# A change to a kernel

A Trainium2 kernel in raw Bass. Each change is traced through the code before it is run; then its result is given, and at the end why.

## The inputs

The reference program's inputs, by name, type and shape:

~~~text
r_uid: int32 [1024]
r_mid: int32 [1024]
r_cat: int32 [1024]
r_historical_mid: int32 [1024, 200]
r_historical_cat: int32 [1024, 200]
r_mask: int32 [1024, 200]
L0_rec_user_table: float32 [100000, 64]
L0_rec_mat_table: float32 [1000000, 64]
L0_rec_cat_table: float32 [1000, 64]
L0_rec_lau_w1: float32 [512, 256]
L0_rec_lau_b1: float32 [256]
L0_rec_lau_w2: float32 [256, 128]
L0_rec_lau_b2: float32 [128]
L0_rec_lau_w3: float32 [128, 1]
L0_rec_lau_b3: float32 [1]
L0_rec_bn0_g: float32 [448]
L0_rec_bn0_b: float32 [448]
L0_rec_mlp_w1: float32 [448, 512]
L0_rec_mlp_b1: float32 [512]
L0_rec_bn1_g: float32 [512]
L0_rec_bn1_b: float32 [512]
L0_rec_mlp_w2: float32 [512, 256]
L0_rec_mlp_b2: float32 [256]
L0_rec_bn2_g: float32 [256]
L0_rec_bn2_b: float32 [256]
L0_rec_mlp_w3: float32 [256, 2]
L0_rec_mlp_b3: float32 [2]
~~~

## The kernel

This version passes the check below.

~~~python
from contextlib import ExitStack
import concourse.bass as bass
from concourse import mybir
F32 = mybir.dt.float32
I32 = mybir.dt.int32
F16 = mybir.dt.float16
BF16 = mybir.dt.bfloat16
ALU = mybir.AluOpType
ACT = mybir.ActivationFunctionType
AX = mybir.AxisListType
P = 128
B, T, E = 1024, 200, 64
F = 2 * E
GB = 16
U = P // GB
J = T // U
G = B // GB
RING = 4
NP = 2 * T
H1, H2 = 256, 128
C1 = H1 // P
WR = 4
PAIRS = GB // 2
K = 12
QUAD = 4
QUADS = [(j, min(QUAD, K - j)) for j in range(0, K, QUAD)]
CAT_AT = {1 + n: (j // QUAD, j, min(2, K - j)) for n, j in enumerate(range(0, K, 2))}
QUAD_AT = {2 * i: i for i in range(len(QUADS))}
PLAIN = [(j, min(QUAD, J - j)) for j in range(K, J, QUAD)]
TR_AT = {4: [QUADS[0], PLAIN[0]], 5: [QUADS[1], PLAIN[1]], 6: PLAIN[2:], 7: QUADS[2:]}
TR_ORDER = [chunk for q in sorted(TR_AT) for chunk in TR_AT[q]]
NCH = len(TR_ORDER)
BT = B // P
M1, M2, NO = 512, 256, 2
DX = 7 * E
EPS = 1e-5
NCAT = 1000
NC = -(-NCAT // P)
BIG = 2.0 ** 31
HALF = 512
def build(nc, ins, out):
    with ExitStack() as ctx:
        def sb(name, shape, dt=F32):
            return ctx.enter_context(nc.sbuf_tensor(name, shape, dt))
        def sem(name):
            return ctx.enter_context(nc.semaphore(name))
        w = {k[len("L0_rec_"):]: v for k, v in ins.items() if k.startswith("L0_rec_")}
        idx = sb("idx", [P, RING, 2, J], I32)
        hist = [sb(f"hist{s}", [P, J, F]) for s in range(RING)]
        histT = sb("histT", [P, 2, GB, T])
        h1T = sb("h1T", [P, 2, C1, NP])
        h2f = sb("h2f", [P, 2, NP])
        h2T = sb("h2T", [P, 2, 2, GB * T], F16)
        onehot = sb("onehot", [P, 2, NC, QUAD * P], BF16)
        catrow = sb("catrow", [P, QUAD * P], F16)
        catf = sb("catf", [P, K], F16)
        table = sb("table", [P, NC, 3, E], BF16)
        catid = sb("catid", [P, NC])
        cati = sb("cati", [P, NC], I32)
        identh = sb("identh", [P, P], F16)
        weff = sb("weff", [P, WR, 2, H1])
        wsum = sb("wsum", [P, J, 2, GB])
        xT = sb("xT", [P, 4, B])
        cbT = sb("cbT", [P, C1, B])
        cur_s = sb("cur_s", [P, RING, GB])
        cb_s = sb("cb_s", [P, RING, C1, GB])
        valid = sb("valid", [P, G, J])
        off = sb("off", [P, G, J])
        mraw = off[:, :, :].bitcast(I32)
        maskf = sb("maskf", [P, G, J])
        wmean = sb("wmean", [P, G, J])
        w1 = sb("w1", [P, 4, H1])
        wac = sb("wac", [P, H1])
        wbc = sb("wbc", [P, H1])
        w2 = sb("w2", [P, C1, H2])
        w2h = sb("w2h", [P, C1, H2])
        w3 = sb("w3", [P, 1])
        w3p = sb("w3p", [P, 3], BF16)
        w3r = sb("w3r", [P, 1])
        w3h = sb("w3h", [P, P])
        vec = sb("vec", [P, 8])
        b1v, b2v, b3v = vec[:, 0:2], vec[:, 2:3], vec[:, 3:4]
        b2f, b3f = vec[:, 4:5], vec[:, 5:6]
        onesP = sb("onesP", [P, P])
        neg1 = sb("neg1", [1, 1])
        ident = sb("ident", [P, P])
        same = sb("same", [P, P])
        blk = sb("blk", [P, GB])
        cidx = sb("cidx", [P, 3, BT], I32)
        cnt = sb("cnt", [P, G])
        rcnt = sb("rcnt", [P, G])
        s3 = sb("s3", [P, J])
        sc = sb("sc", [P, J])
        gm = sb("gm", [1, GB])
        scm = sb("scm", [P, J])
        ex = sb("ex", [P, J])
        pr = sb("pr", [P, J])
        mx = sb("mx", [P, 1])
        gmx = sb("gmx", [1, P])
        nmx = sb("nmx", [P, 1])
        rs = sb("rs", [P, 1])
        rden = sb("rden", [P, 1])
        w3m = sb("w3m", [P, M2 // P, NO])
        gb0 = sb("gb0", [P, 2, 4])
        gb1 = sb("gb1", [P, 3, M1 // P])
        gb2 = sb("gb2", [P, 3, M2 // P])
        b3m = sb("b3m", [P, NO])
        st = sb("st", [P, 4, 2, 6])
        mv = sb("mv", [P, 4, 2])
        bs = sb("bs", [P, 7, 4])
        outs = sb("outs", [P, BT, NO])
        h2w = h2T[:, :, :, :].rearrange("p s a n -> p (s a n)").bitcast(F32)
        W0 = GB * T
        curg = h2w[:, W0:W0 + BT * F].rearrange("p (k f) -> p k f", k=BT)
        userg = h2w[:, W0 + BT * F:W0 + BT * (F + E)].rearrange("p (k f) -> p k f", k=BT)
        tabf = histT[:, 1, :, :].rearrange("p b n -> p (b n)")[:, 0:NC * E].rearrange("p (c e) -> p c e", c=NC)
        mlpw = onehot[:, :, :, :].rearrange("p a c n -> p (a c n)").bitcast(F32)
        w1m = mlpw[:, 0:4 * M1].rearrange("p (c n) -> p c n", c=4)
        w2m = mlpw[:, 4 * M1:4 * M1 + (M1 // P) * M2].rearrange("p (c n) -> p c n", n=M2)
        y1 = h2w[:, 0:4 * B].rearrange("p (c n) -> p c n", c=4)
        y2 = histT[:, :, :, :].rearrange("p a b n -> p (a b n)")[:, 0:2 * B].rearrange("p (c n) -> p c n", c=2)
        ps = [ctx.enter_context(nc.psum_tensor(f"ps{i}", [P, 512], F32)) for i in range(8)]
        l1_ps = ps[0:2]
        l2_ps = ps[2]
        tr_ps = ps[3:5]
        row_ps = ps[6]
        cat_ps = ps[7]
        s_ps = ps[5][:, 0:3 * J]
        nmx_ps = ps[5][:, 80:81]
        den_ps = ps[5][:, 81:82]
        sum_ps = ps[5][:, 96:128]
        mx_ps = ps[5][0:1, P:2 * P]
        gathered = [sem(f"gathered{s}") for s in range(RING)]
        idx_ready = [sem(f"idx_ready{s}") for s in range(RING)]
        hist_free = sem("hist_free")
        gather_begun = sem("gather_begun")
        load_begun = sem("load_begun")
        weights_ready = sem("weights_ready")
        mlp_ready = sem("mlp_ready")
        mask_ready = sem("mask_ready")
        table_ready = sem("table_ready")
        cidx_ready = sem("cidx_ready")
        cur_ready = sem("cur_ready")
        consts0 = sem("consts0")
        consts = sem("consts")
        setup_dve = sem("setup_dve")
        setup_pe = sem("setup_pe")
        tr_done = sem("tr_done")
        tr_out = sem("tr_out")
        catf_ready = sem("catf_ready")
        row_done = sem("row_done")
        row_out = sem("row_out")
        onehot_ready = sem("onehot_ready")
        cat_done = sem("cat_done")
        cat_out = sem("cat_out")
        cur_out = sem("cur_out")
        weff_ready = sem("weff_ready")
        l1_done = sem("l1_done")
        h1_ready = sem("h1_ready")
        l2_done = sem("l2_done")
        h2_ready = sem("h2_ready")
        h2_split = sem("h2_split")
        l3_done = sem("l3_done")
        parts_added = sem("parts_added")
        biased = sem("biased")
        masked = sem("masked")
        mx_ready = sem("mx_ready")
        mxt_done = sem("mxt_done")
        gm_ready = sem("gm_ready")
        gmx_ready = sem("gmx_ready")
        nmx_done = sem("nmx_done")
        nmx_ready = sem("nmx_ready")
        exp_done = sem("exp_done")
        den_done = sem("den_done")
        rden_ready = sem("rden_ready")
        pr_ready = sem("pr_ready")
        wsum_ready = sem("wsum_ready")
        sums_out = sem("sums_out")
        bn_dve = sem("bn_dve")
        mlp_pe = sem("mlp_pe")
        mlp_act = sem("mlp_act")
        out_ready = sem("out_ready")
        var_ready = sem("var_ready")
        root_ready = sem("root_ready")
        stored = sem("stored")
        setup_dve_chain = sem("dve_chain")
        mid_v = ins["r_historical_mid"].rearrange("b (u j) -> (b u) j", u=U)
        cat_v = ins["r_historical_cat"].rearrange("b (u j) -> (b u) j", u=U)
        mask_v = ins["r_mask"].rearrange("(g b) (u j) -> (b u) g j", g=G, u=U)
        def columns(half, q):
            return half.rearrange("p (j b u) -> p b j u", j=J, u=U)[:, 2 * q:2 * q + 2, :, :]
        NCAT2 = len(CAT_AT)
        NG = 2 * J - K
        NWD = 6
        NMD = 15
        block = ctx.enter_context(nc.Block())
        @block.sync
        def _(sp):
            for k, n in enumerate(("r_mid", "r_cat", "r_uid")):
                sp.dma_start(cidx[:, k, :], ins[n].rearrange("(p k) -> p k", k=BT)).then_inc(cidx_ready, 16)
            for s in range(RING):
                sp.dma_start(idx[:, s, 0, :], mid_v[s * P:(s + 1) * P, :]).then_inc(idx_ready[s], 16)
                sp.dma_start(idx[:, s, 1, :], cat_v[s * P:(s + 1) * P, :]).then_inc(idx_ready[s], 16)
            sp.dma_start(w1[:, :, :], w["lau_w1"].rearrange("(c p) n -> p c n", p=P)).then_inc(weights_ready, 16)
            sp.dma_start(w2[:, :, :], w["lau_w2"].rearrange("(c p) n -> p c n", p=P)).then_inc(weights_ready, 16)
            sp.dma_start(w3[:, :], w["lau_w3"]).then_inc(weights_ready, 16)
            sp.dma_start(b1v, w["lau_b1"].rearrange("(c p) -> p c", p=P), allow_slow_non_contiguous=True).then_inc(weights_ready, 16)
            sp.dma_start(b2v, w["lau_b2"].rearrange("(p a) -> p a", a=1)).then_inc(weights_ready, 16)
            sp.dma_start(b3v, w["lau_b3"].rearrange("(a n) -> a n", a=1).broadcast_to([P, 1])).then_inc(weights_ready, 16)
            full = NCAT // P * P
            sp.dma_start(tabf[:, 0:NC - 1, :], w["cat_table"][0:full, :].rearrange("(c p) e -> p c e", p=P)).then_inc(table_ready, 16)
            sp.dma_start(tabf[0:NCAT - full, NC - 1, :], w["cat_table"][full:NCAT, :]).then_inc(table_ready, 16)
            sp.dma_start(mraw, mask_v).then_inc(mask_ready, 16)
            sp.dma_start(w3m[:, :, :], w["mlp_w3"].rearrange("(c p) n -> p c n", p=P)).then_inc(mlp_ready, 16)
            for k, n in enumerate(("bn0_g", "bn0_b")):
                sp.dma_start(gb0[0:E, k, 0:1], w[n][0:E].rearrange("(p a) -> p a", a=1)).then_inc(mlp_ready, 16)
                sp.dma_start(gb0[:, k, 1:4], w[n][E:DX].rearrange("(c p) -> p c", p=P), allow_slow_non_contiguous=True).then_inc(mlp_ready, 16)
            for k, n in enumerate(("bn1_g", "bn1_b", "mlp_b1")):
                sp.dma_start(gb1[:, k, :], w[n].rearrange("(c p) -> p c", p=P), allow_slow_non_contiguous=True).then_inc(mlp_ready, 16)
            for k, n in enumerate(("bn2_g", "bn2_b", "mlp_b2")):
                sp.dma_start(gb2[:, k, :], w[n].rearrange("(c p) -> p c", p=P), allow_slow_non_contiguous=True).then_inc(mlp_ready, 16)
            sp.dma_start(b3m[:, :], w["mlp_b3"].rearrange("(a n) -> a n", a=1).broadcast_to([P, NO])).then_inc(mlp_ready, 16)
            with sp.Fori(1, G // RING) as it:
                for s in range(RING):
                    sp.wait_ge(gathered[s], it * (NG * 16))
                    sp.sem_inc(load_begun, 1)
                    sp.wait_ge(catf_ready, it * RING + (s - RING + 1))
                    row = it * (RING * P) + s * P
                    sp.dma_start(idx[:, s, 0, :], mid_v[bass.ds(row, P), :]).then_inc(idx_ready[s], 16)
                    sp.dma_start(idx[:, s, 1, :], cat_v[bass.ds(row, P), :]).then_inc(idx_ready[s], 16)
            sp.wait_ge(cat_done, G * NCAT2)
            sp.dma_start(w1m[0:E, 0, :], w["mlp_w1"][0:E, :]).then_inc(mlp_ready, 16)
            sp.dma_start(w1m[:, 1:4, :], w["mlp_w1"][E:DX, :].rearrange("(c p) n -> p c n", p=P)).then_inc(mlp_ready, 16)
            sp.dma_start(w2m[:, :, :], w["mlp_w2"].rearrange("(c p) n -> p c n", p=P)).then_inc(mlp_ready, 16)
            sp.wait_ge(out_ready, 1)
            sp.dma_start(out.rearrange("(p k) n -> p k n", k=BT), outs[:, :, :]).then_inc(stored, 16)
            sp.wait_ge(stored, 16)
        @block.gpsimd
        def _(pool):
            def gather(dst, table, col, done):
                nc.gpsimd.indirect_dma_start(out=dst, out_offset=None, in_=table,
                                             in_offset=bass.IndirectOffsetOnAxis(ap=col, axis=0)).then_inc(done, 16)
            nc.gpsimd.memset(onesP[:, :], 1.0).then_inc(consts0, 1)
            nc.gpsimd.memset(neg1[:, :], -1.0).then_inc(consts0, 1)
            nc.gpsimd.iota(cati[:, :], pattern=[[P, NC]], base=0, channel_multiplier=1).then_inc(consts, 1)
            pool.wait_ge(cidx_ready, 48)
            for k in range(BT):
                gather(curg[:, k, 0:E], w["mat_table"], cidx[:, 0, k:k + 1], cur_ready)
                gather(curg[:, k, E:F], w["cat_table"], cidx[:, 1, k:k + 1], cur_ready)
                gather(userg[:, k, :], w["user_table"], cidx[:, 2, k:k + 1], cur_ready)
            pool.wait_ge(consts0, 2)
            nc.gpsimd.affine_select(out=ident[:, :], in_=onesP[:, :], compare_op=ALU.is_equal, fill=0.0, base=0,
                                    pattern=[[-1, P]], channel_multiplier=1).then_inc(consts0, 1)
            sv = same[:, :].rearrange("p (b u) -> p b u", u=U)
            ov = onesP[:, :].rearrange("p (b u) -> p b u", u=U)
            nc.gpsimd.affine_select(out=sv, in_=ov, compare_op=ALU.is_ge, fill=0.0, base=0,
                                    pattern=[[-U, GB], [0, U]], channel_multiplier=1).then_inc(consts0, 1)
            nc.gpsimd.affine_select(out=blk[:, :], in_=onesP[:, 0:GB], compare_op=ALU.is_ge, fill=0.0, base=0,
                                    pattern=[[-U, GB]], channel_multiplier=1).then_inc(consts0, 1)
            pool.wait_ge(consts0, 5)
            nc.gpsimd.affine_select(out=sv, in_=sv, compare_op=ALU.is_ge, fill=0.0, base=U - 1,
                                    pattern=[[U, GB], [0, U]], channel_multiplier=-1).then_inc(consts, 1)
            nc.gpsimd.affine_select(out=blk[:, :], in_=blk[:, :], compare_op=ALU.is_ge, fill=0.0, base=U - 1,
                                    pattern=[[U, GB]], channel_multiplier=-1).then_inc(consts, 1)
            with pool.Fori(0, G // RING) as it:
                for s in range(RING):
                    pool.wait_ge(idx_ready[s], it * 32 + 32)
                    pool.wait_ge(hist_free, it * RING + (s + 1))
                    pool.sem_inc(gather_begun, 1)
                    for j in range(J):
                        gather(hist[s][:, j, 0:E], w["mat_table"], idx[:, s, 0, j:j + 1], gathered[s])
                        if j >= K:
                            gather(hist[s][:, j, E:F], w["cat_table"], idx[:, s, 1, j:j + 1], gathered[s])
        @block.tensor
        def _(pe):
            mm = nc.tensor.matmul
            pe.sem_inc(hist_free, RING)
            pe.wait_ge(cur_ready, 3 * BT * 16)
            pe.wait_ge(consts0, 5)
            for k in range(BT):
                nc.tensor.transpose(ps[k // 4][:, (k % 4) * P:(k % 4 + 1) * P], curg[:, k, :], ident[:, :])
                t = nc.tensor.transpose(ps[2 + k // 4][0:E, (k % 4) * P:(k % 4 + 1) * P], userg[:, k, :], ident[:, :])
            t.then_inc(setup_pe, 1)
            pe.wait_ge(setup_dve, 1)
            for c in range(C1):
                mm(ps[4][:, 0:1], w2h[:, c, :], onesP[:, 0:1], start=(c == 0), stop=(c == C1 - 1))
            mm(ps[5][:, 0:1], w3h[:, :], onesP[:, 0:1], start=True, stop=True)
            pe.wait_ge(consts, 3)
            mm(ps[5][:, 64:64 + G], same[:, :], cnt[:, :], start=True, stop=True).then_inc(setup_pe, 1)
            pe.wait_ge(setup_dve, 2)
            for c in range(C1):
                for h in range(2):
                    t = mm(ps[2 * c + h][:, :], wac[:, c * P:(c + 1) * P], xT[:, 1, h * HALF:(h + 1) * HALF],
                           start=True, stop=True)
            t.then_inc(setup_pe, 1)
            pe.wait_ge(setup_dve, 3)
            def transpose_chunk(it, s, chunk):
                g = it * RING + s
                k = TR_ORDER.index(chunk)
                n = g * NCH + k
                if k == 0:
                    pe.wait_ge(gathered[s], it * (NG * 16) + NG * 16)
                if not (type(n) is int and n < 2):
                    pe.wait_ge(tr_out, n - 1)
                j0, nj = chunk
                if j0 < K:
                    pe.wait_ge(cat_out, g * NCAT2 + (j0 + nj + 1) // 2)
                for j in range(nj):
                    t = nc.tensor.transpose(tr_ps[(s * NCH + k) % 2][:, j * P:(j + 1) * P], hist[s][:, j0 + j, :], ident[:, :])
                t.then_inc(tr_done, 1)
            def spread_categories(g, i):
                if i == 0:
                    pe.wait_ge(catf_ready, g + 1)
                n = g * len(QUADS) + i
                if not (type(n) is int and n < 1):
                    pe.wait_ge(row_out, n)
                j0, nj = QUADS[i]
                for j in range(nj):
                    t = mm(row_ps[:, j * P:(j + 1) * P], catf[:, j0 + j:j0 + j + 1].broadcast_to([P, P]), identh[:, :],
                           start=True, stop=True)
                t.then_inc(row_done, 1)
            def category_rows(g, s, q):
                i, j0, nj = CAT_AT[q]
                n = g * NCAT2 + j0 // 2
                pe.wait_ge(onehot_ready, g * len(QUADS) + (i + 1))
                if not (type(n) is int and n < 1):
                    pe.wait_ge(cat_out, n)
                slot = (s * len(QUADS) + i) % 2
                for j in range(nj):
                    col = (j0 + j - i * QUAD) * P
                    for c in range(NC):
                        t = mm(cat_ps[:, j * 3 * E:(j + 1) * 3 * E], onehot[:, slot, c, col:col + P],
                               table[:, c, :, :].rearrange("p s e -> p (s e)"), start=(c == 0), stop=(c == NC - 1))
                t.then_inc(cat_done, 1)
            def layer2(n, q):
                pe.wait_ge(h1_ready, n * 2 + 2)
                if not (type(n) is int and n < 1):
                    pe.wait_ge(h2_ready, n)
                for c in range(C1):
                    t = mm(l2_ps[:, 0:NP], w2h[:, c, :], h1T[:, q % 2, c, :], start=(c == 0), stop=(c == C1 - 1))
                t.then_inc(l2_done, 1)
            def scores(b, bs_):
                pe.wait_ge(h2_split, b * PAIRS + PAIRS)
                if not (type(b) is int and b < 1):
                    pe.wait_ge(sums_out, b)
                for j in range(J):
                    for part in range(2):
                        t = mm(s_ps[:, 3 * j:3 * j + 3], h2T[:, bs_ % 2, part, j * P:(j + 1) * P], w3p[:, :],
                               start=(part == 0), stop=(part == 1))
                t.then_inc(l3_done, 1)
            def step(it, s, tr, main, back):
                g = it * RING + s
                for q in range(PAIRS):
                    if tr and q in QUAD_AT:
                        spread_categories(g, QUAD_AT[q])
                    if main:
                        n = (g - 1) * PAIRS + q
                        if q == 0:
                            pe.wait_ge(tr_out, g * NCH)
                        pe.wait_ge(weff_ready, n + 1)
                        for c in range(C1):
                            if not (type(n) is int and n < 1):
                                pe.wait_ge(h1_ready, n * 2 + (c - 1))
                            for r in range(2):
                                t = mm(l1_ps[c][:, r * T:(r + 1) * T], weff[:, q % WR, r, c * P:(c + 1) * P],
                                       histT[:, (s + 1) % 2, 2 * q + r, :], start=True, stop=True)
                            t.then_inc(l1_done, 1)
                    if tr and q == PAIRS - 1:
                        for chunk in TR_AT[q]:
                            transpose_chunk(it, s, chunk)
                    if q == 0 and back:
                        layer2((g - 1) * PAIRS - 1, PAIRS - 1)
                    if q > 0 and main:
                        layer2((g - 1) * PAIRS + q - 1, q - 1)
                    if back and q == 2:
                        pe.wait_ge(mx_ready, g - 1)
                        nc.tensor.transpose(mx_ps, mx[:, :], ident[:, :]).then_inc(mxt_done, 1)
                    if back and q == 3:
                        pe.wait_ge(gmx_ready, g - 1)
                        mm(nmx_ps, gmx[0:1, :], neg1[:, :], start=True, stop=True).then_inc(nmx_done, 1)
                    if back and q == 4:
                        pe.wait_ge(exp_done, g - 1)
                        mm(den_ps, same[:, :], rs[:, :], start=True, stop=True).then_inc(den_done, 1)
                    if back and q == 5:
                        pe.wait_ge(wsum_ready, g - 1)
                        for j in range(J):
                            t = mm(sum_ps, hist[(s + 2) % RING][:, j, :], wsum[:, j, :, :].rearrange("p k b -> p (k b)"),
                                   start=(j == 0), stop=(j == J - 1))
                        t.then_inc(hist_free, 1)
                    if tr and q in CAT_AT:
                        category_rows(g, s, q)
                    if tr and q in TR_AT and q < PAIRS - 1:
                        for chunk in TR_AT[q]:
                            transpose_chunk(it, s, chunk)
                    if back and q == 1:
                        scores(g - 2, s)
            for s in range(RING):
                step(0, s, True, s >= 1, s >= 2)
            with pe.Fori(1, G // RING) as it:
                for s in range(RING):
                    step(it, s, True, True, True)
            step(G // RING, 0, False, True, True)
            step(G // RING, 1, False, False, True)
            pe.wait_ge(mlp_ready, NMD * 16)
            pe.wait_ge(bn_dve, 1)
            for c in range(4):
                for h in range(2):
                    for k in range(4):
                        kp = E if k == 0 else P
                        t = mm(ps[2 * c + h][:, :], w1m[0:kp, k, c * P:(c + 1) * P], xT[0:kp, k, h * HALF:(h + 1) * HALF],
                               start=(k == 0), stop=(k == 3))
                    t.then_inc(mlp_pe, 1)
            pe.wait_ge(bn_dve, 2)
            for c in range(2):
                for h in range(2):
                    for k in range(4):
                        t = mm(ps[2 * c + h][:, :], w2m[:, k, c * P:(c + 1) * P], y1[:, k, h * HALF:(h + 1) * HALF],
                               start=(k == 0), stop=(k == 3))
                    t.then_inc(mlp_pe, 1)
            pe.wait_ge(bn_dve, 3)
            yv = y2.rearrange("p c (b k) -> p c k b", k=BT)
            for k in range(BT):
                for c in range(2):
                    t = mm(ps[4][:, k * NO:(k + 1) * NO], yv[:, c, k, :], w3m[:, c, :], start=(c == 0), stop=(c == 1))
            t.then_inc(mlp_pe, 1)
        @block.scalar
        def _(act):
            def step(it, s, tr, main, back):
                g = it * RING + s
                ms = (s - 1) % RING
                for q in range(PAIRS):
                    if tr and q in QUAD_AT:
                        n = g * len(QUADS) + QUAD_AT[q]
                        nj = QUADS[QUAD_AT[q]][1]
                        act.wait_ge(row_done, n + 1)
                        if not (type(n) is int and n < 1):
                            act.wait_ge(onehot_ready, n)
                        nc.scalar.activation(catrow[:, 0:nj * P], row_ps[:, 0:nj * P], ACT.Identity).then_inc(row_out, 1)
                    if main:
                        n = (g - 1) * PAIRS + q
                        if q == 0:
                            act.wait_ge(cur_out, g)
                        if not (type(n) is int and n < 2):
                            act.wait_ge(l2_done, n - 1)
                        for c in range(C1):
                            act.wait_ge(l1_done, n * 2 + (c + 1))
                            for r in range(2):
                                a = nc.scalar.activation(h1T[:, q % 2, c, r * T:(r + 1) * T],
                                                         l1_ps[c][:, r * T:(r + 1) * T], ACT.Tanh,
                                                         bias=cb_s[:, ms, c, 2 * q + r:2 * q + r + 1], scale=0.5)
                            a.then_inc(h1_ready, 1)
                    if q == 0 and back:
                        tanh2((g - 1) * PAIRS - 1, s, PAIRS - 1)
                    if q > 0 and main:
                        if q == 1 and back and not (type(g) is int and g < 3):
                            act.wait_ge(l3_done, g - 2)
                        tanh2((g - 1) * PAIRS + q - 1, s + 1, q - 1)
                    if back and q == 3:
                        act.wait_ge(nmx_ready, g - 1)
                        nc.scalar.activation(ex[:, :], scm[:, :], ACT.Exp, bias=nmx[:, :],
                                             accum_out=rs[:, :]).then_inc(exp_done, 1)
            def tanh2(n, hs, q):
                act.wait_ge(l2_done, n + 1)
                if not (type(n) is int and n < 2):
                    act.wait_ge(h2_split, n - 1)
                nc.scalar.activation(h2f[:, q % 2, :], l2_ps[:, 0:NP], ACT.Tanh, bias=b2f, scale=0.5)
                nc.scalar.activation(columns(h2T[:, hs % 2, 0, :], q), l2_ps[:, 0:NP].rearrange("p (b j u) -> p b j u", b=2, u=U),
                                     ACT.Tanh, bias=b2f, scale=0.5).then_inc(h2_ready, 1)
            act.wait_ge(setup_dve, 3)
            for s in range(RING):
                step(0, s, True, s >= 1, s >= 2)
            with act.Fori(1, G // RING) as it:
                for s in range(RING):
                    step(it, s, True, True, True)
            step(G // RING, 0, False, True, True)
            step(G // RING, 1, False, False, True)
            def root(which, n):
                act.wait_ge(var_ready, which + 1)
                nc.scalar.activation(bs[:, 5, 0:n], bs[:, 4, 0:n], ACT.Sqrt).then_inc(root_ready, 1)
            act.wait_ge(mlp_ready, NMD * 16)
            root(0, 4)
            for c in range(4):
                for h in range(2):
                    act.wait_ge(mlp_pe, 2 * c + h + 1)
                    nc.scalar.activation(y1[:, c, h * HALF:(h + 1) * HALF], ps[2 * c + h][:, :], ACT.Identity,
                                         bias=gb1[:, 2, c:c + 1]).then_inc(mlp_act, 1)
            root(1, 4)
            for c in range(2):
                for h in range(2):
                    act.wait_ge(mlp_pe, 8 + 2 * c + h + 1)
                    nc.scalar.activation(y2[:, c, h * HALF:(h + 1) * HALF], ps[2 * c + h][:, :], ACT.Identity,
                                         bias=gb2[:, 2, c:c + 1]).then_inc(mlp_act, 1)
            root(2, 2)
        @block.vector
        def _(dve):
            v = nc.vector
            chain = [0]
            order = setup_dve_chain
            def link(i):
                chain[0] += 1
                i.then_inc(order, 1)
                dve.wait_ge(order, chain[0])
            link(v.memset(table[:, NC - 1, :, :], 0.0))
            dve.wait_ge(table_ready, 32)
            for c0, c1, kp in ((0, NC - 1, P), (NC - 1, NC, NCAT - (NC - 1) * P)):
                rest = tabf[0:kp, c0:c1, :]
                for part in range(3):
                    link(v.tensor_copy(table[0:kp, c0:c1, part, :], rest))
                    if part < 2:
                        link(v.tensor_tensor(rest, rest, table[0:kp, c0:c1, part, :], ALU.subtract))
            dve.wait_ge(consts0, 5)
            v.tensor_copy(identh[:, :], ident[:, :])
            dve.wait_ge(consts, 1)
            link(v.tensor_copy(catid[:, :], cati[:, :]))
            dve.wait_ge(weights_ready, NWD * 16)
            dve.wait_ge(consts0, 2)
            v.tensor_scalar(w2h[:, :, :], w2[:, :, :], 0.5, None, ALU.mult)
            v.tensor_scalar(w3h[:, :], onesP[:, :], w3[:, 0:1], 0.5, ALU.mult, ALU.mult)
            link(v.tensor_scalar(w3r[:, :], w3[:, :], 0.5, None, ALU.mult))
            for part in range(3):
                link(v.tensor_copy(w3p[:, part:part + 1], w3r[:, :]))
                if part < 2:
                    link(v.tensor_tensor(w3r[:, :], w3r[:, :], w3p[:, part:part + 1], ALU.subtract))
            v.tensor_tensor(wac[:, :], w1[:, 0, :], w1[:, 2, :], ALU.add)
            v.tensor_tensor(wbc[:, :], w1[:, 1, :], w1[:, 2, :], ALU.subtract)
            dve.wait_ge(mask_ready, 16)
            v.tensor_scalar(valid[:, :, :], mraw, 1.0, None, ALU.is_equal)
            link(v.tensor_copy(maskf[:, :, :], mraw))
            v.tensor_scalar(off[:, :, :], valid[:, :, :], -1.0, BIG, ALU.add, ALU.mult)
            v.tensor_reduce(cnt[:, :], maskf[:, :, :], AX.X, ALU.add).then_inc(setup_dve, 1)
            dve.wait_ge(setup_pe, 1)
            for h in range(2):
                xv = xT[:, 1, :].rearrange("p (b k) -> p k b", k=BT)[:, 4 * h:4 * h + 4, :]
                uv = xT[0:E, 0, :].rearrange("p (b k) -> p k b", k=BT)[:, 4 * h:4 * h + 4, :]
                v.tensor_copy(xv, ps[h][:, :].rearrange("p (k b) -> p k b", k=4))
                i = v.tensor_copy(uv, ps[2 + h][0:E, :].rearrange("p (k b) -> p k b", k=4))
            i.then_inc(setup_dve, 1)
            dve.wait_ge(setup_pe, 2)
            link(v.tensor_copy(rcnt[:, :], ps[5][:, 64:64 + G]))
            link(v.reciprocal(rcnt[:, :], rcnt[:, :]))
            v.tensor_tensor(wmean[:, :, :], maskf[:, :, :], rcnt[:, :].unsqueeze(2).broadcast_to([P, G, J]), ALU.mult)
            v.tensor_scalar(b2f, ps[4][:, 0:1], b2v, 0.5, ALU.add, ALU.mult)
            v.tensor_scalar(b3f, ps[5][:, 0:1], b3v, None, ALU.add)
            v.tensor_scalar(vec[:, 6:8], b1v, 0.5, None, ALU.mult).then_inc(order, 1)
            chain[0] += 1
            dve.wait_ge(order, chain[0])
            dve.wait_ge(setup_pe, 3)
            for c in range(C1):
                for h in range(2):
                    i = v.tensor_scalar(cbT[:, c, h * HALF:(h + 1) * HALF], ps[2 * c + h][:, :], 0.5, vec[:, 6 + c:7 + c],
                                        ALU.mult, ALU.add)
            i.then_inc(setup_dve, 1)
            dve.wait_ge(setup_dve, 3)
            two = [(nj + 1) // 2 for _, nj in QUADS]
            CAT_TAIL = {i: sum((two * 2)[len(two) + i - 1:len(two)]) for i in range(2)}
            def effective(n, cs, q):
                if not (type(n) is int and n < WR):
                    dve.wait_ge(l1_done, n * 2 - 2 * (WR - 1))
                for r in range(2):
                    i = v.scalar_tensor_tensor(weff[:, q % WR, r, :], w1[:, 3, :], cur_s[:, cs % RING, 2 * q + r:2 * q + r + 1],
                                               wbc[:, :], ALU.mult, ALU.add)
                i.then_inc(weff_ready, 1)
            def split(n, hs, q):
                dve.wait_ge(h2_ready, n + 1)
                v.tensor_tensor(columns(h2T[:, hs % 2, 1, :], q), h2f[:, q % 2, :].rearrange("p (b j u) -> p b j u", b=2, u=U),
                                columns(h2T[:, hs % 2, 0, :], q), ALU.subtract).then_inc(h2_split, 1)
            def step(it, s, tr, main, back):
                g = it * RING + s
                for q in range(PAIRS):
                    if tr and q == 0:
                        if not type(it) is int:
                            dve.wait_ge(h1_ready, (g - RING + 1) * (2 * PAIRS))
                        v.tensor_scalar(cur_s[:, s, :], xT[:, 1, bass.ds(g * GB, GB)], 1.0, None, ALU.mult)
                        v.tensor_scalar(cb_s[:, s, :, :], cbT[:, :, bass.ds(g * GB, GB)], 1.0, None,
                                        ALU.mult).then_inc(cur_out, 1)
                        if type(it) is int and s == 0:
                            dve.wait_ge(cur_out, 1)
                            effective(0, 0, 0)
                            effective(1, 0, 1)
                    if tr and q == 0:
                        dve.wait_ge(idx_ready[s], it * 32 + 32)
                        if not (type(g) is int and g < 1):
                            dve.wait_ge(row_done, g * len(QUADS))
                        v.tensor_copy(catf[:, :], idx[:, s, 1, 0:K]).then_inc(catf_ready, 1)
                    if main and q < PAIRS - 2:
                        effective((g - 1) * PAIRS + q + 2, s - 1, q + 2)
                    if main and q >= PAIRS - 2 and tr:
                        if q == PAIRS - 2:
                            dve.wait_ge(cur_out, g + 1)
                        effective(g * PAIRS + q - (PAIRS - 2), s, q - (PAIRS - 2))
                    if tr and q in QUAD_AT:
                        i = QUAD_AT[q]
                        n = g * len(QUADS) + i
                        slot, nj = (s * len(QUADS) + i) % 2, QUADS[i][1]
                        dve.wait_ge(row_out, n + 1)
                        if not (type(n) is int and n < 2):
                            dve.wait_ge(cat_done, g * NCAT2 + (2 * (i - 2) + 2 if i >= 2 else -CAT_TAIL[i]))
                        for c in range(NC):
                            h = v.tensor_scalar(onehot[:, slot, c, 0:nj * P], catrow[:, 0:nj * P], catid[:, c:c + 1], None,
                                                ALU.is_equal)
                        h.then_inc(onehot_ready, 1)
                    if back and q == 2:
                        dve.wait_ge(mxt_done, g - 1)
                        v.tensor_reduce(gm[:, :], mx_ps.rearrange("p (b u) -> p b u", u=U), AX.X, ALU.max).then_inc(gm_ready, 1)
                        dve.wait_ge(gm_ready, g - 1)
                        v.tensor_copy(gmx[:, :].rearrange("p (b u) -> p b u", u=U),
                                      gm[:, :].unsqueeze(2).broadcast_to([1, GB, U])).then_inc(gmx_ready, 1)
                    if back and q == 3:
                        dve.wait_ge(nmx_done, g - 1)
                        v.tensor_copy(nmx[:, :], nmx_ps).then_inc(nmx_ready, 1)
                        v.tensor_tensor(wsum[:, :, 1, :],
                                        wmean[:, bass.ds(g - 2, 1), :].rearrange("p a j -> p (a j)").unsqueeze(2).broadcast_to([P, J, GB]),
                                        blk[:, :].unsqueeze(1).broadcast_to([P, J, GB]), ALU.mult)
                    if back and q == 4:
                        dve.wait_ge(den_done, g - 1)
                        v.reciprocal(rden[:, :], den_ps).then_inc(rden_ready, 1)
                        dve.wait_ge(rden_ready, g - 1)
                        v.scalar_tensor_tensor(pr[:, :], ex[:, :], rden[:, 0:1],
                                               maskf[:, bass.ds(g - 2, 1), :].rearrange("p a j -> p (a j)"),
                                               ALU.mult, ALU.mult).then_inc(pr_ready, 1)
                        dve.wait_ge(pr_ready, g - 1)
                        v.tensor_tensor(wsum[:, :, 0, :], pr[:, :].unsqueeze(2).broadcast_to([P, J, GB]),
                                        blk[:, :].unsqueeze(1).broadcast_to([P, J, GB]), ALU.mult).then_inc(wsum_ready, 1)
                    if tr and q in CAT_AT:
                        i, j0, nj = CAT_AT[q]
                        dve.wait_ge(cat_done, g * NCAT2 + (j0 // 2 + 1))
                        if q == 1 and not type(it) is int:
                            dve.wait_ge(hist_free, g + 1)
                        v.tensor_reduce(hist[s][:, j0:j0 + nj, E:F],
                                        cat_ps[:, 0:nj * 3 * E].rearrange("p (j s e) -> p j e s", j=nj, s=3), AX.X,
                                        ALU.add).then_inc(cat_out, 1)
                    if back and q == 5:
                        dve.wait_ge(hist_free, RING + g - 1)
                        v.tensor_scalar(xT[:, 2:4, bass.ds((g - 2) * GB, GB)],
                                        sum_ps.rearrange("p (k b) -> p k b", k=2), 1.0, None, ALU.mult).then_inc(sums_out, 1)
                    for chunk in TR_AT[q] if tr and q in TR_AT else []:
                        k = TR_ORDER.index(chunk)
                        dve.wait_ge(tr_done, g * NCH + (k + 1))
                        if k == 0 and not (type(g) is int and g < 2):
                            dve.wait_ge(l1_done, (g - 1) * (2 * PAIRS))
                        j0, nj = chunk
                        dst = histT[:, s % 2, :, :].rearrange("p b (j u) -> p j b u", u=U)[:, j0:j0 + nj, :, :]
                        src = tr_ps[(s * NCH + k) % 2][:, 0:nj * P].rearrange("p (j b u) -> p j b u", j=nj, u=U)
                        v.tensor_copy(dst, src).then_inc(tr_out, 1)
                    if q == 0 and back:
                        split((g - 1) * PAIRS - 1, s, PAIRS - 1)
                    if q > 0 and main:
                        split((g - 1) * PAIRS + q - 1, s + 1, q - 1)
                    if back and q == 1:
                        m = g - 2
                        dve.wait_ge(l3_done, g - 1)
                        v.tensor_reduce(s3[:, :], s_ps.rearrange("p (j w) -> p j w", w=3), AX.X, ALU.add).then_inc(parts_added, 1)
                        dve.wait_ge(parts_added, g - 1)
                        v.scalar_tensor_tensor(sc[:, :], s3[:, :], b3f, valid[:, bass.ds(m, 1), :].rearrange("p a j -> p (a j)"),
                                               ALU.add, ALU.mult).then_inc(biased, 1)
                        dve.wait_ge(biased, g - 1)
                        v.tensor_tensor(scm[:, :], sc[:, :], off[:, bass.ds(m, 1), :].rearrange("p a j -> p (a j)"),
                                        ALU.add).then_inc(masked, 1)
                        dve.wait_ge(masked, g - 1)
                        v.tensor_reduce(mx[:, :], scm[:, :], AX.X, ALU.max).then_inc(mx_ready, 1)
            for s in range(RING):
                step(0, s, True, s >= 1, s >= 2)
            with dve.Fori(1, G // RING) as it:
                for s in range(RING):
                    step(it, s, True, True, True)
            step(G // RING, 0, False, True, True)
            step(G // RING, 1, False, False, True)
            dve.wait_ge(sums_out, G)
            def norm_scale(which, x, parts, gb):
                n = len(parts)
                link(v.memset(mv[:, :, :], 1.0))
                for c, kp in enumerate(parts):
                    for h in range(2):
                        i = v.bn_stats(st[0:kp, c, h, :], x[0:kp, c, h * HALF:(h + 1) * HALF])
                link(i)
                for c, kp in enumerate(parts):
                    i = v.bn_aggr(mv[0:kp, c, :], st[0:kp, c, :, :].rearrange("p h s -> p (h s)"))
                link(i)
                v.tensor_scalar(bs[:, 4, 0:n], mv[:, 0:n, 1], EPS, None, ALU.add).then_inc(var_ready, 1)
                dve.wait_ge(root_ready, which + 1)
                link(v.reciprocal(bs[:, 0, 0:n], bs[:, 5, 0:n]))
                link(v.tensor_tensor(bs[:, 6, 0:n], bs[:, 0, 0:n], bs[:, 0, 0:n], ALU.mult))
                link(v.tensor_tensor(bs[:, 6, 0:n], bs[:, 6, 0:n], bs[:, 4, 0:n], ALU.mult))
                link(v.tensor_scalar(bs[:, 6, 0:n], bs[:, 6, 0:n], -0.5, 1.5, ALU.mult, ALU.add))
                link(v.tensor_tensor(bs[:, 0, 0:n], bs[:, 0, 0:n], bs[:, 6, 0:n], ALU.mult))
                link(v.tensor_tensor(bs[:, 1, 0:n], bs[:, 0, 0:n], gb[:, 0, 0:n], ALU.mult))
                link(v.tensor_tensor(bs[:, 2, 0:n], mv[:, 0:n, 0], bs[:, 1, 0:n], ALU.mult))
                link(v.tensor_tensor(bs[:, 3, 0:n], gb[:, 1, 0:n], bs[:, 2, 0:n], ALU.subtract))
            dve.wait_ge(mlp_ready, NMD * 16)
            link(v.memset(gb0[E:P, :, 0:1], 1.0))
            norm_scale(0, xT, [E, P, P, P], gb0)
            for c, kp in enumerate([E, P, P, P]):
                i = v.tensor_scalar(xT[0:kp, c, :], xT[0:kp, c, :], bs[0:kp, 1, c:c + 1], bs[0:kp, 3, c:c + 1],
                                    ALU.mult, ALU.add)
            i.then_inc(bn_dve, 1)
            for which, (y, n, got, gb) in enumerate(((y1, 4, 8, gb1), (y2, 2, 12, gb2)), 1):
                dve.wait_ge(mlp_act, got)
                norm_scale(which, y, [P] * n, gb)
                for c in range(n):
                    i = v.tensor_scalar(y[:, c, :], y[:, c, :], bs[:, 1, c:c + 1], bs[:, 3, c:c + 1], ALU.mult, ALU.add)
                link(i)
                for c in range(n):
                    i = v.scalar_tensor_tensor(y[:, c, :], y[:, c, :], 0.1, y[:, c, :], ALU.mult, ALU.max)
                i.then_inc(bn_dve, 1)
            dve.wait_ge(mlp_pe, 13)
            v.tensor_tensor(outs[:, :, :], ps[4][:, 0:BT * NO].rearrange("p (k n) -> p k n", n=NO),
                            b3m[:, :].unsqueeze(1).broadcast_to([P, BT, NO]), ALU.add).then_inc(out_ready, 1)
_INS=["r_uid","r_mid","r_cat","r_historical_mid","r_historical_cat","r_mask"]+["L0_rec_"+x for x in "user_table mat_table cat_table lau_w1 lau_b1 lau_w2 lau_b2 lau_w3 lau_b3 bn0_g bn0_b mlp_w1 mlp_b1 bn1_g bn1_b mlp_w2 mlp_b2 bn2_g bn2_b mlp_w3 mlp_b3".split()]
def kernel(**inputs):
    import numpy as _np
    import concourse.bacc as _bacc
    from concourse import mybir as _mybir
    from concourse.bass_utils import run_bass_kernel_spmd as _run
    nc = _bacc.Bacc("TRN2", target_bir_lowering=False, num_devices=1)
    arrays, aps = {}, {}
    for name in _INS:
        a = _np.ascontiguousarray(inputs[name])
        arrays[f"in_{name}_dram"] = a
        aps[name]=nc.dram_tensor(f"in_{name}_dram", a.shape, _mybir.dt.from_np(a.dtype), kind="ExternalInput").ap()
    out = nc.dram_tensor("out_0_dram", (1024,2), _mybir.dt.float32, kind="ExternalOutput").ap()
    build(nc, aps, out)
    r = _run(nc, [arrays], core_ids=[0])
    return r.results[0]["out_0_dram"]
~~~

## The check

Each version is built for the chip and then run in the instruction-level simulator with its race detector on. The run must end, and the outputs must be finite and agree with the reference within bounds. A version can fail by a data race, a semaphore race, a deadlock, NaN or inf, wrong values, a read of memory that it has not written, or a refusal by the build. The simulator fills memory that was never written with NaN and refuses most reads of bytes that still belong to an earlier tile. The race detector takes semaphore waits and drains, with what follows from them, as order. Queue order serves between TensorE's matmuls and transposes, except in the row-tile case below; on another engine it does not order a compute instruction's write after an earlier compute instruction's read, whatever the distance. It also counts as data races, when nothing orders them, two engines on one PSUM bank and 32-partition quadrant, reads included; two matmuls from different row tiles of one tiling mode into one bank and quadrant; and two Pool instructions in which different Q7 cores both read or both write the same 16 partitions, the cores being counted from each operand's start partition. A wait on an engine's compute instruction covers its earlier compute instructions. Most reads of SBUF or PSUM bytes last written under another tensor's name are refused, padding included.

## Change 1, to the kernel above

~~~diff
--- before.py
+++ after.py
@@ -28,6 +28,7 @@
 QUAD_AT = {2 * i: i for i in range(len(QUADS))}
 PLAIN = [(j, min(QUAD, J - j)) for j in range(K, J, QUAD)]
 TR_AT = {4: [QUADS[0], PLAIN[0]], 5: [QUADS[1], PLAIN[1]], 6: PLAIN[2:], 7: QUADS[2:]}
+SUM_FROM = 5
 TR_ORDER = [chunk for q in sorted(TR_AT) for chunk in TR_AT[q]]
 NCH = len(TR_ORDER)
 BT = B // P
@@ -319,7 +320,7 @@
                     t = mm(row_ps[:, j * P:(j + 1) * P], catf[:, j0 + j:j0 + j + 1].broadcast_to([P, P]), identh[:, :],
                            start=True, stop=True)
                 t.then_inc(row_done, 1)
-            def category_rows(g, s, q):
+            def category_rows(g, s, q, between):
                 i, j0, nj = CAT_AT[q]
                 n = g * NCAT2 + j0 // 2
                 pe.wait_ge(onehot_ready, g * len(QUADS) + (i + 1))
@@ -331,14 +332,19 @@
                     for c in range(NC):
                         t = mm(cat_ps[:, j * 3 * E:(j + 1) * 3 * E], onehot[:, slot, c, col:col + P],
                                table[:, c, :, :].rearrange("p s e -> p (s e)"), start=(c == 0), stop=(c == NC - 1))
+                        if c % 4 == 3 and c < NC - 1:
+                            between(q)
                 t.then_inc(cat_done, 1)
-            def layer2(n, q):
+            def layer2(n, q, between):
                 pe.wait_ge(h1_ready, n * 2 + 2)
                 if not (type(n) is int and n < 1):
                     pe.wait_ge(h2_ready, n)
                 for c in range(C1):
                     t = mm(l2_ps[:, 0:NP], w2h[:, c, :], h1T[:, q % 2, c, :], start=(c == 0), stop=(c == C1 - 1))
+                    if c == 0:
+                        between(q + 1)
                 t.then_inc(l2_done, 1)
+                between(q + 1)
             def scores(b, bs_):
                 pe.wait_ge(h2_split, b * PAIRS + PAIRS)
                 if not (type(b) is int and b < 1):
@@ -348,11 +354,21 @@
                         t = mm(s_ps[:, 3 * j:3 * j + 3], h2T[:, bs_ % 2, part, j * P:(j + 1) * P], w3p[:, :],
                                start=(part == 0), stop=(part == 1))
                 t.then_inc(l3_done, 1)
+            def sum_tile(g, s, j):
+                if j == 0:
+                    pe.wait_ge(wsum_ready, g - 1)
+                t = mm(sum_ps, hist[(s + 2) % RING][:, j, :], wsum[:, j, :, :].rearrange("p k b -> p (k b)"),
+                       start=(j == 0), stop=(j == J - 1), skip_group_check=True)
+                if j == J - 1:
+                    t.then_inc(hist_free, 1)
             def step(it, s, tr, main, back):
                 g = it * RING + s
+                tiles = iter(range(J))
+                def between(q, n=1):
+                    if back and q >= SUM_FROM:
+                        for _, j in zip(range(n), tiles):
+                            sum_tile(g, s, j)
                 for q in range(PAIRS):
-                    if tr and q in QUAD_AT:
-                        spread_categories(g, QUAD_AT[q])
                     if main:
                         n = (g - 1) * PAIRS + q
                         if q == 0:
@@ -364,14 +380,19 @@
                             for r in range(2):
                                 t = mm(l1_ps[c][:, r * T:(r + 1) * T], weff[:, q % WR, r, c * P:(c + 1) * P],
                                        histT[:, (s + 1) % 2, 2 * q + r, :], start=True, stop=True)
+                                if r == 0:
+                                    between(q)
                             t.then_inc(l1_done, 1)
+                            between(q)
+                    if tr and q in QUAD_AT:
+                        spread_categories(g, QUAD_AT[q])
                     if tr and q == PAIRS - 1:
                         for chunk in TR_AT[q]:
                             transpose_chunk(it, s, chunk)
                     if q == 0 and back:
-                        layer2((g - 1) * PAIRS - 1, PAIRS - 1)
+                        layer2((g - 1) * PAIRS - 1, PAIRS - 1, between)
                     if q > 0 and main:
-                        layer2((g - 1) * PAIRS + q - 1, q - 1)
+                        layer2((g - 1) * PAIRS + q - 1, q - 1, between)
                     if back and q == 2:
                         pe.wait_ge(mx_ready, g - 1)
                         nc.tensor.transpose(mx_ps, mx[:, :], ident[:, :]).then_inc(mxt_done, 1)
@@ -381,14 +402,10 @@
                     if back and q == 4:
                         pe.wait_ge(exp_done, g - 1)
                         mm(den_ps, same[:, :], rs[:, :], start=True, stop=True).then_inc(den_done, 1)
-                    if back and q == 5:
-                        pe.wait_ge(wsum_ready, g - 1)
-                        for j in range(J):
-                            t = mm(sum_ps, hist[(s + 2) % RING][:, j, :], wsum[:, j, :, :].rearrange("p k b -> p (k b)"),
-                                   start=(j == 0), stop=(j == J - 1))
-                        t.then_inc(hist_free, 1)
                     if tr and q in CAT_AT:
-                        category_rows(g, s, q)
+                        category_rows(g, s, q, between)
+                    if q == PAIRS - 1:
+                        between(q, J)
                     if tr and q in TR_AT and q < PAIRS - 1:
                         for chunk in TR_AT[q]:
                             transpose_chunk(it, s, chunk)
@@ -568,6 +585,11 @@
                 g = it * RING + s
                 for q in range(PAIRS):
                     if tr and q == 0:
+                        dve.wait_ge(idx_ready[s], it * 32 + 32)
+                        if not (type(g) is int and g < 1):
+                            dve.wait_ge(row_done, g * len(QUADS))
+                        v.tensor_copy(catf[:, :], idx[:, s, 1, 0:K]).then_inc(catf_ready, 1)
+                    if tr and q == 0:
                         if not type(it) is int:
                             dve.wait_ge(h1_ready, (g - RING + 1) * (2 * PAIRS))
                         v.tensor_scalar(cur_s[:, s, :], xT[:, 1, bass.ds(g * GB, GB)], 1.0, None, ALU.mult)
@@ -577,11 +599,6 @@
                             dve.wait_ge(cur_out, 1)
                             effective(0, 0, 0)
                             effective(1, 0, 1)
-                    if tr and q == 0:
-                        dve.wait_ge(idx_ready[s], it * 32 + 32)
-                        if not (type(g) is int and g < 1):
-                            dve.wait_ge(row_done, g * len(QUADS))
-                        v.tensor_copy(catf[:, :], idx[:, s, 1, 0:K]).then_inc(catf_ready, 1)
                     if main and q < PAIRS - 2:
                         effective((g - 1) * PAIRS + q + 2, s - 1, q + 2)
                     if main and q >= PAIRS - 2 and tr:
@@ -629,10 +646,6 @@
                         v.tensor_reduce(hist[s][:, j0:j0 + nj, E:F],
                                         cat_ps[:, 0:nj * 3 * E].rearrange("p (j s e) -> p j e s", j=nj, s=3), AX.X,
                                         ALU.add).then_inc(cat_out, 1)
-                    if back and q == 5:
-                        dve.wait_ge(hist_free, RING + g - 1)
-                        v.tensor_scalar(xT[:, 2:4, bass.ds((g - 2) * GB, GB)],
-                                        sum_ps.rearrange("p (k b) -> p k b", k=2), 1.0, None, ALU.mult).then_inc(sums_out, 1)
                     for chunk in TR_AT[q] if tr and q in TR_AT else []:
                         k = TR_ORDER.index(chunk)
                         dve.wait_ge(tr_done, g * NCH + (k + 1))
@@ -642,10 +655,10 @@
                         dst = histT[:, s % 2, :, :].rearrange("p b (j u) -> p j b u", u=U)[:, j0:j0 + nj, :, :]
                         src = tr_ps[(s * NCH + k) % 2][:, 0:nj * P].rearrange("p (j b u) -> p j b u", j=nj, u=U)
                         v.tensor_copy(dst, src).then_inc(tr_out, 1)
-                    if q == 0 and back:
-                        split((g - 1) * PAIRS - 1, s, PAIRS - 1)
-                    if q > 0 and main:
-                        split((g - 1) * PAIRS + q - 1, s + 1, q - 1)
+                    if q < 2 and back:
+                        split((g - 1) * PAIRS - 2 + q, s, PAIRS - 2 + q)
+                    if q >= 2 and main:
+                        split((g - 1) * PAIRS + q - 2, s + 1, q - 2)
                     if back and q == 1:
                         m = g - 2
                         dve.wait_ge(l3_done, g - 1)
@@ -658,6 +671,10 @@
                                         ALU.add).then_inc(masked, 1)
                         dve.wait_ge(masked, g - 1)
                         v.tensor_reduce(mx[:, :], scm[:, :], AX.X, ALU.max).then_inc(mx_ready, 1)
+                    if back and q == PAIRS - 1:
+                        dve.wait_ge(hist_free, RING + g - 1)
+                        v.tensor_scalar(xT[:, 2:4, bass.ds((g - 2) * GB, GB)],
+                                        sum_ps.rearrange("p (k b) -> p k b", k=2), 1.0, None, ALU.mult).then_inc(sums_out, 1)
             for s in range(RING):
                 step(0, s, True, s >= 1, s >= 2)
             with dve.Fori(1, G // RING) as it:
~~~

### Trace

**1. The diff, hunk by hunk.**
- `SUM_FROM = 5`: a new constant for the tensor queue.
- `category_rows(..., between)`: calls `between(q)` after c = 3 inside a bank 7 group.
- `layer2(n, q, between)`: calls `between(q + 1)` twice, once after c = 0 and once after `l2_done`.
- `sum_tile`: one matmul of the history sum (bank 5, `hist`, `wsum`). It waits for `wsum_ready` at j = 0 and increments `hist_free` at j = J-1.
- PE `step`: adds the iterator `tiles` and the function `between`. `spread_categories` moves behind the layer 1 matmuls, which also call `between(q)`.
- Both `layer2` calls pass `between`. The block sum at q == 5 goes, and `between(q, J)` comes at q == 7.
- DVE: the `catf` copy moves ahead of the `cur_s` copy. The `sum_ps` evacuation moves from q == 5 to q == 7. `split` runs one pair later.

**2. Sizes.** J = 25, PAIRS = 8, G = 64, RING = 4, QUADS has 3 entries, NCAT2 = 6, NC = 8. No buffer or bank is added.

**3. The moved `catf` copy.** Its waits move with it: `idx_ready[s]` at `it * 32 + 32`, and `row_done` at `g * 3`. The last row matmul of step g-1 is issued at q = 4 of that step, so the wait covers every read of the old `catf`. Can the idx wait now block `cur_out`? At g = 4 the reload of idx slot 0 needs `gathered[0]` from round 0 and `catf_ready >= 1`, both from earlier steps. The `cur_s` copy keeps its own `h1_ready >= (g-3)*16`, so its protection did not come from the `catf` waits.

**4. `spread_categories` behind layer 1.** ACT at q = 0 waits for `row_done` before its layer 1 tanh. PE now issues layer 1 first, so does layer 1 need that tanh? It waits for `h1_ready` at `n * 2 + (c - 1)`, at most 2n, and those come from pair n-1. For n = 0, c = 0 and c = 1 skip the wait. PE then reaches the spread, whose `catf_ready >= g + 1` comes from the start of the DVE step. No cycle here.

**5. The later `split`.** For g = 1 (main only), q = 2..7 split pairs 0..5. At g = 2, q = 0 gives n = 8 - 2 = 6 and q = 1 gives n = 7, both with `hs = s`, the slot `(1 + 1) % 2 = 0` in which group 0 was written. At g = 65 the last is 64*8 - 1 = 511. `tanh2(n)` waits for `h2_split >= n - 1`, which is split n-2, issued by DVE at q-1 when ACT is at q. The `h2f` slot is therefore free. `scores` at q = 1 waits for `h2_split >= (g-1)*8`; its last split is issued at DVE q = 1, ahead of the DVE wait on `l3_done`, and that split needs only ACT and `layer2` from q = 0, provided PE completes that `layer2`.

**6. The history sum in bank 5.** The DVE reads of `s_ps`, `mx_ps`, `nmx_ps` and `den_ps` precede `wsum_ready` in the DVE chain, so a sum matmul behind that wait is ordered after them. The `sum_ps` read waits for `hist_free >= RING + g - 1`, which is 4 initial plus g-1 sums. The next `scores` waits for `sums_out >= g - 1` of this numbering. The bank is covered if the 25 tiles sit between these points. The interleaved groups use other banks (0, 1, 2, 7, and 3 and 4 for the transposes), so a `first_mm` there clears no bits of bank 5; the Trainium skill's PSUM page confines the clearing to the output's own bank and quadrants.

**7. Number of tiles.** `zip(range(n), tiles)` asks the range first, so when it ends no tile is lost. The call `between(q, J)` at q = 7 flushes the rest in every `back` step, j = 24 included.

**8. When does the first tile come?** The guard is `if back and q >= SUM_FROM`, where q is the argument rather than the loop's q. The calls, one at a time:
- Layer 1 passes the loop's q: tiles from q = 5.
- `category_rows` passes the loop's q as well: tiles at q = 5 and 6.
- `layer2((g - 1) * PAIRS + q - 1, q - 1, between)` passes q-1, and `between(q + 1)` restores the loop's q.
- `layer2((g - 1) * PAIRS - 1, PAIRS - 1, between)` is called at loop q == 0. Its parameter is 7, so `between(q + 1)` is `between(8)`.

8 >= 5 holds, and this call happens only when `back` is true. Thus the first tile is issued at loop q = 0.

**9. Following it, g = 2 (`step(0, 2, True, True, True)`).** PE issues layer 1 for n = 8; its `between(0)` calls do nothing. It spreads quad 0, then enters `layer2(7, 7, between)`. After c = 0, `between(8)` takes j = 0 and calls `sum_tile(2, 2, 0)`, which emits `pe.wait_ge(wsum_ready, g - 1)`, so `wsum_ready >= 1`.

Who raises it? Only the DVE line `.then_inc(wsum_ready, 1)`, under `if back and q == 4`. In steps 0 and 1 `back` is false, so the value is 0. In step 2 DVE must first pass `split(7, ...)` at q = 1, which waits for `h2_ready >= 8`. ACT's `tanh2(7)` waits for `l2_done >= 8`, and that increment is on the c = 1 matmul of this same `layer2`, which PE queues after the `wsum_ready` wait.

**10. Is there another way out?** Even past that, `wsum_ready` needs `l3_done` (scores, PE q = 1), `mxt_done` (q = 2), `nmx_done` (q = 3) and `den_done` (q = 4), all later on the PE queue. No other increment or initial `sem_inc` touches `wsum_ready`. The cycle is PE on `wsum_ready`, DVE on `h2_ready`, ACT on `l2_done`, back to PE. It does not depend on timing.

**11. Anything earlier?** Steps g = 0 and g = 1 have `back` false, so no tile is issued there. Their changed orders close by steps 3 to 5. The operands of the sum matmul are those of the removed loop; the new argument `skip_group_check=True` fits a group interleaved with others, and the printed lines give no ground for a refusal.

**12. Weighing.** The certain fault is the `between(8)` call at loop q = 0 of the first `back` step. It places the wait for `wsum_ready` in front of everything from which that semaphore is made. No race or wrong value is found before it. The forecast is that the run stops at g = 2 with PE, ACT and DVE waiting on each other.

Verdict before the run: it deadlocks (chance of passing: 2 in 100).

### Result

The version deadlocked.

~~~text
DeadlockException: Deadlock detected!
simulate(): machine quiescent with 25 timeline(s) still parked — deadlock:
  core 0 I-1175: parked on SemWait { wait: SyncWait { sync_type: semaphore, id: 150, ant_name: Some("wsum_ready"), wait_mode: sem_ge_imm, wait_value: Some(1), wait_reg: None }, receive_overhead_ns: 29 }
  core 0 I-252: parked on SemWait { wait: SyncWait { sync_type: semaphore, id: 108, ant_name: Some("hist_free"), wait_mode: sem_ge_reg, wait_value: None, wait_reg: Some("Pool_tmp_249") }, receive_overhead_ns: 8 }
  core 0 I-4049: parked on SemWait { wait: SyncWait { sync_type: semaphore, id: 133, ant_name: Some("l2_done"), wait_mode: sem_ge_imm, wait_value: Some(8), wait_reg: None }, receive_overhead_ns: 4 }
  core 0 I-5352: parked on SemWait { wait: SyncWait { sync_type: semaphore, id: 127, ant_name: Some("cat_done"), wait_mode: sem_ge_imm, wait_value: Some(13), wait_reg: None }, receive_overhead_ns: 7 }
[cut]
~~~

## Trying a fix

Steps 8 and 9 found it: I-1175 is the tensor queue at `wsum_ready` 1, I-4049 the tanh at `l2_done` 8. The vector queue stopped one line sooner, at `cat_done` 13 = 2 * 6 + 1, category work of q = 1. The message is cut. `layer2` must pass pair 7's successor as q = 0.

~~~diff
--- before.py
+++ after.py
@@ -343,7 +343,7 @@
                     t = mm(l2_ps[:, 0:NP], w2h[:, c, :], h1T[:, q % 2, c, :], start=(c == 0), stop=(c == C1 - 1))
                     if c == 0:
-                        between(q + 1)
+                        between((q + 1) % PAIRS)
                 t.then_inc(l2_done, 1)
-                between(q + 1)
+                between((q + 1) % PAIRS)
             def scores(b, bs_):
                 pe.wait_ge(h2_split, b * PAIRS + PAIRS)
~~~

Pair 7 now gives `between(0)`, which the guard turns away, while pairs 0 to 6 still give 1 to 7. The first tile comes at q = 5, after the den matmul of q = 4 from which `wsum_ready` follows. The flush at q = 7 still issues every remaining tile before the vector queue waits for `hist_free`. The remaining risk is a fault the deadlock hid, in the interleaved groups or the later `split`; counted through steps 2, 64 and 65, none shows. Chance of passing: 88 in 100.

The patched version passed the check.

The run confirms that the build ends with right values and no race; it was not run on a chip. The patch cures the fault, adds no wait and gives up nothing of change 1; both `layer2` calls of `between` are mended. Two forecast lines need correcting. "The first tile comes at q = 5" fails in step 65, where only `between(q, J)` at q = 7 issues tiles. "before the vector queue waits" is not an order: that queue may wait first. Also, "one line sooner" is inexact: the `cat_done` wait stands several lines before the `split` call of q = 1.

## Why change 1 failed

The rule that decides the case comes from the code: one queue cannot pass its own unmet wait, so a wait must stand behind the work of that queue from which the awaited count follows, directly or through other queues. Before change 1, the block stood under `if back and q == 5`, behind that work. A chip would hang too (not run): the Trainium skill's hang page names unsatisfiable waits as a cause, and its TensorE page keeps matmuls in program order.

The trace in hindsight. The forecast of a deadlock at g = 2 was right, and step 8 decided it.

Step 9 holds in its numbers for the tensor and scalar queues. It names `split(7, ...)` as what DVE must first pass, but the `cat_done` wait of q = 1 stands ahead of that split.

Step 10 is therefore false in "DVE on `h2_ready`"; PE's `category_rows` closes that leg. Step 12 carries the same error: ACT waits for PE, but neither PE nor DVE is parked on a wait for ACT.

Step 5 has the same omission in "needs only ACT and `layer2` from q = 0".

The patched version keeps the late split, the moved `catf` copy and the interleaved bank 5 group. The check found no fault in them together; none was run alone.

To carry over. When work guarded by a loop position is called from a helper, evaluate the guard with the argument of every call site, the wrapped call for the previous group's last pair included, and check that any wait it emits stands behind the work of this queue that the awaited count needs.
